# A change to a kernel

A Trainium2 kernel in raw Bass. Each change is traced through the code before it is run; then its result is given, and at the end why.

## The inputs

From the reference program:

~~~python
kernel_name = 'mk_seq_postln_d1_jaxref_r8_8f351b'
~~~

The reference program's inputs, by name, type and shape:

~~~text
L0_attn_x: float32 [8, 512, 128]
L0_attn_Wq: float32 [128, 1024]
L0_attn_Wk: float32 [128, 1024]
L0_attn_Wv: float32 [128, 1024]
L0_attn_Wo: float32 [1024, 128]
L0_attn_null_k: float32 [1, 16, 1, 64]
L0_attn_null_v: float32 [1, 16, 1, 64]
L0_attn_logit_scale: float32 [16]
L0_ffn_wg: float32 [32, 128]
L0_ffn_w1: float32 [32, 128, 128]
L0_ffn_w2: float32 [32, 128, 128]
L0_ffn_w3: float32 [32, 128, 128]
L0_ffn_sw1: float32 [128, 128]
L0_ffn_sw2: float32 [128, 128]
L0_ffn_sw3: float32 [128, 128]
~~~

## The kernel

This version passes the check below. Parts that the changes do not touch are left out, as marked.

~~~python
from contextlib import ExitStack
import concourse.bass as bass
from concourse import mybir
F32 = mybir.dt.float32
F16 = mybir.dt.float16
BF16 = mybir.dt.bfloat16
I32 = mybir.dt.int32
U32 = mybir.dt.uint32
ALU = mybir.AluOpType
ACT = mybir.ActivationFunctionType
AX = mybir.AxisListType.X
NB, T, C, H, D = 8, 512, 128, 16, 64
E, TOPK, NG = 32, 4, 8
N = NB * T
CAP = int(1.25 * N * TOPK / E)
NT = N // 128
ROW = 130
FAR = 1 << 20
EPS = 1e-5
NEG = -1e30
SPARE = 60000.0
OFF = [0, 512, 1024, 896]
LEN = [512, 384, 256, 128]
SEGS = [(0, 512, [0]), (512, 512, [1, 3]), (1024, 256, [2])]
BARE = (1, 2)
LM = 7
PBUF = 3
NVO_AT = 1
FR = 1024
F0 = 0
F1 = 0.85
HOLD = 4
KQ_AT = (-11, -10, -10, -9)
V_AT = (0, -1)
X_AT = (-24, -18, -4)
NULL_AT = 21
LATE = LM
NGP = 12
ND = 2
NE = E - ND
NA = 4
SHARED = -1
DENSE = ([(SHARED, b) for b in range(NB)] + [(d, b) for d in range(ND) for b in range(NB)]
         + [(ND + j, NB - 1) for j in range(NA)])
WEIGHTS = list(range(ND + NA))
SPLITS = [0, SHARED, *range(1, NA + ND)]
def set_of(d):
    return d if d == SHARED else NA + d if d < ND else d - ND
def expert(x_):
    return NE - 1 - x_
def before_in_batch(i):
    return max((k + 1 for k in range(i) if DENSE[k][1] == DENSE[i][1]), default=0)
PAUSES = (26, 12, 4, 9, 3, 5, 5, 7)
NH = 16 * NB
SPARE_AT = 0
EARLY = ((("max", 1, 2), ("pair", 1), ("project qk",), ("high qk",), ("max", 0, 1), ("copy qk",), ("place",),
# ... lines 57 to 59 left out
ORDER = (("max", 1, 2), ("take y",), ("place",), ("slow",), ("take y",), ("copy v",), ("project qk",), ("high p",),
# ... lines 61 to 77 left out
MAX_TILES = (((3, 0),), ((2, 0), (0, 384)))
class Count:
    def __init__(self, sem):
        self.sem, self.n = sem, 0
    def up(self, by=1):
        self.n += by
        return (self.sem, self.n)
class Line:
    def __init__(self, e):
        self.e, self.met = e, {}
    def wait_ge(self, sem, value):
        if sem is not None and self.met.get(sem.num, 0) < value:
            self.met[sem.num] = value
            self.e.wait_ge(sem, value)
def bank_for(half=None):
    return 7 if half is None else 6 + half
def columns(name, q, half=None):
    width = 128 if name in ("turn", "x1 turn", "r turn", "out") else 32
    if half is None:
        return slice(width * q, width * q + width)
    o = {"turn": 0, "out": 0, "r turn": 256, "x1 turn": 256, "gate": 0, "powers": 64, "places": 128}[name] + width * (q - 2 * half)
    return slice(o, o + width)
def span(half=None):
    return (0, 4) if half is None else (2 * half, 2 * half + 2)
def last_of(half):
    return half[0] if half else 1
def plan(count):
    steps, marks = [], {}
    c = {name: count(name) for name in (
        "c_x", "c_pm", "c_am", "c_dm", "c_st", "c_mx", "c_pj", "c_pv", "c_exp", "c_hc", "c_aj", "c_ttr",
# ... lines 108 to 111 left out
    def step(*what):
        steps.append(what)
    def mark(name, *key, by, n=1):
        marks[(name, *key)] = c[by].up(n)
    taken, clock, free_at, free = False, 0, 0, ()
    def pause(n):
        until = clock + n
        while clock < until:
            yield
    def take():
        nonlocal taken
        while taken or clock < free_at:
            yield
        taken = True
    def release(*keys):
        nonlocal taken, free, free_at
        taken, free_at, free = False, clock + HOLD, keys
    def gate_products():
        yield from take()
        step("nvo product", free)
        mark("nvo pe", 0, by="c_pm")
        yield
# ... lines 134 to 144 left out
    def x_transpose(b):
        if b:
# ... lines 147 to 152 left out
            mark("xh", b, by="c_xd", n=16)
            marks["xl", b] = marks["xh", b]
            return
        yield from take()
# ... lines 157 to 164 left out
    def null_scores(b):
        yield from take()
        step("null scores", b, free)
        mark("ns_pe", b, by="c_pm")
        yield
        step("null copy", b)
        mark("ns", b, by="c_dm")
        release(("ns", b))
        yield
    pj_free, pj_use, hold = [()] * 4, 0, {}
    vcopies = []
    def proj_qk(u, kind, pp):
        nonlocal pj_use
        k = pj_use % 2
        pj_use += 1
        step("project qk", u, kind, pp, k, pj_free[k])
        pj_free[k] = None
        mark("pj", u, kind, pp, by="c_pj")
        hold[u, kind, pp] = k
    def proj_qk_high(u, kind, pp):
        step("high qk", u, kind, pp, hold[u, kind, pp])
        mark("hi", u, kind, pp, by="c_aj")
        if kind == "q" and pp == 1:
            mark("qdma", u, by=f"c_q{u % 4}", n=32 if u < 3 else 64)
        if u < 3 and kind == "k" and pp == 1:
            mark("kdma", u, by=f"c_k{u}", n=32)
    bare = []
    def proj_qk_copy(u, kind, pp):
        k = hold[u, kind, pp]
        if u in BARE:
            step("bare qk", u, kind, pp, k, len(bare), bare[-6] if len(bare) > 5 else None)
            mark("bare", u, kind, pp, by="c_aj")
            mark("cp", u, kind, pp, by="c_lq")
# ... lines 198 to 203 left out
        if pp == 1:
# ... lines 205 to 208 left out
            elif u > 2:
                mark("kdma", u, by=f"c_k{u % 4}", n=96)
                marks["k2dma", u] = marks["kdma", u]
    def proj_v(u, half):
        nonlocal pj_use
        k = pj_use % 2
        pj_use += 1
        step("project v", u, half, k, pj_free[k])
        pj_free[k] = None
        mark("vproj", u, half, by="c_pj")
        vcopies.append((v_copy, (u, half, k)))
    def v_copy(u, half, k):
        step("copy v", u, half, k)
        mark("vh", u, half, by="c_aj")
        mark("vl", u, half, by="c_dj")
        pj_free[k] = (("vh", u, half), ("vl", u, half))
    mx_free, mx_base = {0: (("wqT", 0),), 1: (("wqT", 1),)}, {}
    def max_pair(n, part, base):
        mx_base[n, part] = base
        store = {0: st_free, 2: mx_free, 5: pj_free}[base]
        step("max pair", n, part, base, store[0] + store[1])
        mark("mx_pe", n, part, by="c_mx")
        store[0] = store[1] = None
    def max_bank(n, part):
        base = mx_base[n // 2 * 2, part]
        step("max", n, part, base)
        mark("mx", n, part, by="c_ttr", n=2 if part else 1)
        {0: st_free, 2: mx_free, 5: pj_free}[base][n % 2] = (("mx", n, part),)
# ... lines 237 to 257 left out
    def scores(n, seg):
        nonlocal st_use
        k = st_use % 2
        st_use += 1
        step("scores", n, seg, k, st_free[k])
        mark("st", n, seg, by="c_st")
        mark("exp", n, seg, by="c_exp")
        st_free[k] = (("exp", n, seg),)
    def high_p(n):
        step("high p", n)
        mark("hc", n, by="c_hc")
    def low_p(n):
        late = n >= NH - LATE
        step("late low p" if late else "low p", n)
        mark("lp", n, by="c_ll" if late else "c_lp")
    def values(n, qs):
        step("values", n, qs)
        mark("pv", n, by="c_pv")
    def take_y(n):
        step("take y 0", n)
        mark("y0", n, by="c_y")
        yield
        step("take y 1", n)
        mark("rd", n, by="c_y")
        yield
        step("take y 2", n)
        mark("y", n, by="c_y")
    def load_x(b):
        step("load x", b)
        mark("x_ld", b, by="c_x", n=16)
    def reload_x(b):
        step("reload x", b)
        mark("xr", b, by="c_xr", n=16)
    def unit_out(u):
# ... lines 292 to 312 left out
        yield from take()
        step("out product", u, 0, free)
        yield
        step("out product", u, 1, ())
        mark("wo", u, by="c_pm")
        yield
# ... lines 319 to 322 left out
    def finish(b, *half):
        whole = not half
        if whole:
            while ("xa", 4 * b + 3) not in marks:
                yield
        def wait(k):
            if whole:
                yield from pause(PAUSES[k])
            else:
                yield
        def bank():
            if whole:
                yield from take()
            else:
                yield
        def unlock(*keys):
            if whole:
                release(*keys)
        def dv(name, by="c_dv"):
            step(name, b, *half)
            mark(name, b, *half, by=by)
        def payload(h):
            step("payload", b, h)
            mark("payx", b, h, by="c_aj")
        def part(name, h):
            if whole or half == (h,):
                step(f"{name} {h}", b)
                mark(f"{name} {h}", b, by="c_dv")
# ... lines 351 to 435 left out
        if whole:
# ... lines 437 to 440 left out
            for h in (0, 1):
                for name in ("dest", "payw", "payi"):
                    marks[name, b, h] = marks[name, b]
    def last_unit():
        b, u = NB - 1, 4 * NB - 1
# ... lines 446 to 471 left out
            mark("xa", u, half, by="c_dm")
            yield
    ready, left = [], []
    def scatter():
        if not left and ready:
            b = ready.pop(0)
            left.extend((b, q, k) for q in range(4) for k in range(4))
        if left:
            b, q, k = left.pop(0)
            step("scatter", b, q, k)
            mark("scat", b, q // 2, by=("c_sc0", "c_sc")[q // 2], n=16)
    def fill_rows(i):
        step("fill", i)
        mark("filled", 0, by="c_fill", n=16)
    def x1_in(b):
        step("x1 split", b)
    def rows_in(x_):
        if x_ < NE:
            step("rows split", x_)
    def tell(*work):
        told = c["c_pe"].up()
        for k, (name, a) in enumerate(work):
            step(name, a, k == len(work) - 1)
            marks[name, a] = told
    def rows_out(x_):
        for k in range(5):
            step("rows out", x_, k)
    begun = []
    def hidden(x_):
        tell(("hidden", x_))
        step("silu", x_)
        step("times", x_)
    def piece_up():
        nonlocal piece
        if piece < len(DENSE):
            tell(("dense up", piece))
            step("dense silu", piece)
            step("dense times", piece)
            begun.append(piece)
            piece += 1
    def product(x_):
        ended = begun[:-1] if piece < len(DENSE) or len(begun) > 1 else begun[:]
        del begun[:len(ended)]
        for i in ended:
            tell(("dense down", i))
        tell(("product", x_))
        step("outs", x_)
        for i in ended:
            step("dense add", i)
        rows_out(x_)
    todo = {}
    def at(ms, fn, *args):
        todo.setdefault(ms, []).append((fn, args))
    for b in range(NB):
        o = 16 * b
        if b:
            at(o + X_AT[0], load_x, b)
        if b:
            at(o + X_AT[1] + (2 if b == 1 else 0), x_transpose, b)
        if b:
            at(o + X_AT[2], null_scores, b)
        at(o + 3, reload_x, b)
    for u in range(4 * NB):
        o = 4 * u
        ahead = KQ_AT if u != 2 else (-11, -11, -10, -9)
        if u:
            at(o + ahead[0], proj_qk, u, "k", 0)
# ... lines 539 to 547 left out
    def place(*more):
        nonlocal clock
        clock += 1
        for gens in (quick, outq, *more):
            tick(gens)
    def tick(gens):
        while gens:
            try:
                next(gens[0])
                return
            except StopIteration:
                gens.pop(0)
# ... lines 560 to 590 left out
    step("split v")
    step("u product")
    mark("u pe", 0, by="c_pm")
    step("u split")
# ... lines 595 to 599 left out
    for ms in range(-8, NH + 3):
# ... lines 601 to 605 left out
        def pick(*fns):
            return [t for t in mine if t[0] in fns]
        def run(jobs):
            for fn, args in jobs:
                fn(*args)
# ... lines 611 to 613 left out
        if ms == NH - 3:
# ... lines 615 to 618 left out
            for x_ in range(NA):
                step("load rows", x_)
        if (ms + LM - 4) % 4 == 0 and 0 <= (ms + LM - 4) // 4 < 4 * NB:
            while quick:
                place(slow)
# ... lines 624 to 633 left out
        for name, *args in EARLY[ms % 2] if ms < 0 else (ORDER, ORDER2, ORDER3, ORDER4)[ms % 4]:
            if name == "scores" and live:
                scores(ms, *args)
            elif name == "values" and ms == NH + 1:
                if ("yc", 4 * NB - 1, 0) not in marks:
                    next(last)
                values(ms - 2, args)
            elif name in ("pair", "max") and args[name == "max"] == 2 and (ms + LM) % 4 < 2:
                continue
            elif name == "pair" and mlive:
                part, *base = args
                max_pair((ms + LM) // 2 * 2, part, *(base or [0 if ms < 0 and len(mx_base) % 2 else 2]))
            elif name == "max" and mlive:
                max_bank((ms + LM) // 2 * 2 + args[0], args[1])
            elif name == "values" and vlive:
                values(ms - 2, args)
            elif name == "high p" and plive:
                high_p(ms - 1)
            elif name == "low p" and plive:
                low_p(ms - 1)
            elif name == "take y":
# ... lines 655 to 670 left out
        assert not ys
        if ms - 3 >= 0 and (ms - 3) % 4 == 3:
            u = (ms - 3) // 4
            if u < 4 * NB - 1:
# ... lines 675 to 677 left out
    while outq or slow:
        place(slow)
    if ready and not left:
        scatter()
    while len(left) > 4:
        scatter()
    halves = [finish(NB - 1, 0), finish(NB - 1, 1)]
    def upto(half, stage, part=None):
        key = (stage, NB - 1) if part else (stage, NB - 1, half)
        while key not in marks:
            next(halves[half])
    next(last)
# ... lines 690 to 701 left out
    upto(1, "payx")
    for half, gen in enumerate(halves):
        for _ in gen:
            pass
# ... lines 706 to 720 left out
    hidden(1)
    product(0)
    step("set split", 2)
    rows_in(3)
# ... lines 725 to 727 left out
    splits = SPLITS[5:]
    forms = list(range(len(WEIGHTS)))
    for x_ in range(1, NE):
        for y_ in range(NA, NA + 2) if x_ == 1 else (x_ + 4,) if x_ + 4 < NE else ():
            step("load rows", y_)
        rows_in(x_ + 3)
        if NA <= x_ + 3 < NE:
            step("ring split", x_ + 3)
        piece_up()
        product(x_)
        if x_ + 2 < NE:
            hidden(x_ + 2)
# ... lines 740 to 753 left out
    for b in range(NB):
        step("share add", 1, b)
    assert piece == len(DENSE) and not begun and not forms and not splits
    return steps, marks, {name: x.sem for name, x in c.items()}
def build(nc, x, Wq, Wk, Wv, Wo, null_k, null_v, logit_scale, wg, w1, w2, w3, sw1, sw2, sw3, out):
    with ExitStack() as ctx:
        program(nc, ctx, x, Wq, Wk, Wv, Wo, null_k, null_v, logit_scale, wg, w1, w2, w3, sw1, sw2, sw3, out)
def program(nc, ctx, x, Wq, Wk, Wv, Wo, null_k, null_v, logit_scale, wg, w1, w2, w3, sw1, sw2, sw3, out):
    def sb(name, shape, dt):
        return ctx.enter_context(nc.sbuf_tensor(name, shape, dt))
    def sem(name):
        return ctx.enter_context(nc.semaphore(name))
    xe = nc.dram_tensor("xe_rows", (E * CAP, ROW), F32, kind="Internal").ap()
    y4 = nc.dram_tensor("y_rows", (N * TOPK, C), F32, kind="Internal").ap()
# ... lines 768 to 771 left out
    KH = sb("KH", [128, 2, 512], F16)
    KL = sb("KL", [128, 2, 512], F16)
    QH = sb("QH", [128, 2, 512], F16)
    QL = sb("QL", [128, 2, 512], F16)
    VHF = sb("VH", [128, 2 * 4 * 4 * 65], F16)
    VH = VHF[:, :].rearrange("p (a b c d) -> p a b c d", a=2, b=4, c=4)
    VL = sb("VL", [128, 2, 4, 4, 64], F16)
    PF = sb("PF", [128, PBUF, 1280], F32)
    PH = sb("PH", [128, PBUF, 1280], F16)
    PL = sb("PL", [128, PBUF, 1280], F16)
    Y = sb("Y", [128, 2, 4, 256], F32)
    R = sb("R", [128, 2, 128], F32)
    BIG = sb("BIG", [128, 2816], F32)
    YT = BIG[:, 0:1024].rearrange("p (a n) -> p a n", a=2)
    RT = sb("RT", [128, 512], F32)
    WQH = sb("WQH", [128, 1024], F16)
    WQL = sb("WQL", [128, 1024], F16)
    WKH = sb("WKH", [128, 1024], F16)
    WKL = sb("WKL", [128, 1024], F16)
    WVH = sb("WVH", [128, 1024], F16)
    WVL = sb("WVL", [128, 1024], F16)
    UH = sb("UH", [128, 16], F16)
    UL = sb("UL", [128, 16], F16)
    WO = sb("WO", [128, 8, 128], F32)
    NVO = sb("NVO", [128, 128], F32)
    WGT = sb("WGT", [128, 32], F32)
    SW = sb("SW", [128, 3, 128], F32)
    X = sb("X", [128, 4, 128], F32)
    XR = sb("XR", [128, 4, 128], F32)
    XHL = sb("XHL", [128, 2, 1024], F16)
    X1 = sb("X1", [128, NT, 128], F32)
    X1T = sb("X1T", [128, 512], F32)
    PAY = sb("PAY", [128, 4, 4, ROW], F32)
    M0 = sb("M0", [128, 512], F32)
    JUNK = sb("JUNK", [128, 2, 512], F16)
    IDF = sb("IDF", [128, 128], F32)
    SPK = sb("SPK", [128, 128], F16)
    ID16 = sb("ID16", [128, 128], F16)
    LT = sb("LT", [128, 128], BF16)
    IDB = sb("IDB", [128, 128], BF16)
    LATER = sb("LATER", [128, 128], BF16)
    ONES = sb("ONES", [128, 128], BF16)
    MXV = sb("MXV", [128, 2, 4, 4, 4, 2], F32)
    NG16 = sb("NG16", [128, 2, 80], F16)
    NMD = sb("NMD", [128, 2, 4, 4], F32)
    PN = sb("PN", [128, 3, 4, 4], F32)
    MROW = sb("MROW", [4, 512], F16)
    D4 = sb("D4", [128, 2, 4], F32)
    RD = sb("RD", [128, 2, 4, 4], F32)
    XA = sb("XA", [128, 2, 4, 128], F32)
    ST6 = sb("ST6", [128, 4, 6], F32)
    MV = sb("MV", [128, 4, 2], F32)
    VE = sb("VE", [128, 4], F32)
    RS = sb("RS", [128, 4], F32)
    NME = sb("NME", [128, 4], F32)
    SH1 = sb("SH1", [128, 4], F32)
    MHALF = sb("MHALF", [128, 4], F32)
    IO32 = sb("IO32", [128, 32], F32)
    EACH = IO32[:, :].unsqueeze(1).broadcast_to((128, 4, 32))
    LG = sb("LG", [128, 4, 32], F32)
    LMX = sb("LMX", [128, 4], F32)
    EX = sb("EX", [128, 4, 32], F32)
    SM = sb("SM", [128, 4], F32)
    GM = sb("GM", [128, 4, 8], F32)
    G8 = sb("G8", [128, 4, 8], F32)
    DROP = sb("DROP", [128, 4, 8], F32)
    MS = sb("MS", [128, 4, 32], F32)
    V8 = sb("V8", [128, 4, 8], F32)
    I8 = sb("I8", [128, 4, 8], U32)
    IFA = sb("IFA", [128, NT, 4], F32)
    SW4 = sb("SW4", [128, 4], F32)
    SWE = sb("SWE", [128, 4], F32)
    RW = sb("RW", [128, 4], F32)
    OH = sb("OH", [128, 4, 4, 32], BF16)
    MASK = sb("MASK", [128, 4, 32], BF16)
    BASE = sb("BASE", [128, 2, 32], F32)
    POS = sb("POS", [128, 4, 32], F32)
    PO = sb("PO", [128, 4, 4, 32], F32)
    PK = sb("PK", [128, 4, 4], F32)
    OV = sb("OV", [128, 4, 4], F32)
    DF = sb("DF", [128, 4, 4], F32)
    DEST = sb("DEST", [128, 4, 4], I32)
    LS = sb("LS", [128, 3, 16], F32)
    SB2 = sb("SB2", [128, 3, 44], F32)
    KW = sb("KW", [128, NT, 4], F32)
    KP = sb("KP", [128, 2, NT, 4], F32)
    TOK = sb("TOK", [128, NT], F32)
    AH = sb("AH", [128, 4, 4, 4], BF16)
    AHS = sb("AHS", [128, 4, 4], F32)
    GATE = sb("GATE", [128, 8, 5], F32)
    PLACE = sb("PLACE", [128, 8, 5], I32)
    GW = sb("GW", [128, ND, NT], F32)
    GA = sb("GA", [128, NA, 4], F32)
    PS = ctx.enter_context(nc.psum_tensor("PS", [128, 8, 512], F32))
    XH, XL = XHL[:, :, 0:512], XHL[:, :, 512:1024]
    XS = BIG[:, 1024:1536].bitcast(F16)
    STG16 = BIG[0:16, 2560:2816]
    spare = BIG[:, 2048:2560]
    NKB, NVB = spare[:, 0:128], spare[:, 128:256]
    WGS = spare[0:32, 256:384]
    NKC = STG16[:, 0:256].rearrange("p (a b) -> p a b", a=2)
    steps, marks, s = plan(lambda name: Count(sem(name)))
    def at(*key):
        if key in marks:
            return marks[key]
        assert key[1] < 0, key
        return None, 0
# ... lines 879 to 884 left out
    HIGH = {"k": 1, "q": 2, "v": 3}
# ... lines 886 to 891 left out
    s_wsh, s_wsl, s_sil, s_hs, s_oc = (
        sem(n) for n in ("s_wsh", "s_wsl", "s_sil", "s_hs", "s_oc"))
# ... lines 894 to 899 left out
    LAST = 4 * NB - 1
    x_b = x.rearrange("b (q p) c -> b p q c", p=128)
    def parts_of(name, b, half=None):
        if b < NB - 1:
            return ((name, b),)
        return tuple((name, b, h) for h in (0, 1) if half in (None, h))
    pay_rows = PAY[:, :, :, :].rearrange("p a b r -> p (a b) r")
    STG = X1[:, :, :].rearrange("p a b -> p (a b)")
    wq_f, wk_f, wv_f = STG[:, 0:1024], STG[:, 1024:2048], STG[:, 2048:3072]
    wqs, wqT = BIG[:, 0:1024], BIG[:, 1024:2048]
    MISC = PS[:, 7, :]
# ... lines 911 to 914 left out
    def negated(u):
        return NG16[:, u % 2, 0:16].rearrange("p (q h) -> p q h", q=4)
    acc = PS[:, 4, 0:260].rearrange("p (q d) -> p q d", q=4)
    def ratios(b):
        return R[:, b % 2, 0:64].rearrange("p (q h) -> p q h", q=4)
    def null_of(u):
        b, g = divmod(u, 4)
        return MXV[:, b % 2, :, g, :, 1]
    def weights_of(kind):
        return {"k": (WKH, WKL), "q": (WQH, WQL), "v": (WVH, WVL)}[kind]
    def bare(j):
        return PF[:, j % 3, 512 * (j // 3 % 2):512 * (j // 3 % 2) + 512]
    def bank_of_proj(k):
        return PS[:, (5, 6, 0, 1)[k], :]
    def flat(t):
        return t[:, :, :, :, :].rearrange("p a b c d -> p (a b c d)").bitcast(F32)
    ph1, ph3, ph4, ph2 = flat(K1), flat(K2), flat(Q1), flat(Q2)
    X1TA = ph3.bitcast(F16).rearrange("p (b w n) -> p b w n", b=NB, w=2)
    EW = ph1[:, 0:1536].rearrange("p (s w n) -> p s w n", s=4, w=3)
    HS = ph1[:, 1536:2816].rearrange("p (s n) -> p s n", s=2)
    XS16 = ph1[:, 2816:4096].bitcast(F16).rearrange("p (s w n) -> p s w n", s=2, w=2)
    DSIL = PF[:, 2, 0:1024].rearrange("p (s n) -> p s n", s=2)
    DH = ph4[:, 3072:4096].rearrange("p (s n) -> p s n", s=2)
    XE = ph2[:, 0:3900].rearrange("p (s k r) -> p s k r", s=6, k=5)
    XT = PL[:, :, :].rearrange("p s (w n) -> p s w n", w=2)
    X1S = PH[:, :, 0:1024].rearrange("p s (w n) -> p s w n", w=2)
    SIL = Y[:, :, :, :].rearrange("p s a b -> p s (a b)")
    def rows_of(x_):
        o = 640 * ((x_ + 2) % 4)
        return BIG[:, o:o + 640].rearrange("p (k n) -> p k n", k=5)
    xe_e = xe.rearrange("(e k p) r -> e p k r", e=E, k=5)
    def words(t):
        return t.rearrange("p a n -> p (a n)").bitcast(F32) if len(t.shape) == 3 else t.bitcast(F32)
    def three_of(t):
        return t.rearrange("p (m n) -> p m n", m=3)
    def split_of(t):
        return t.bitcast(F16).rearrange("p (w n) -> p w n", w=2)
    kh, kl, qh, ql = words(KH[:, :, :]), words(KL[:, :, :]), words(QH[:, :, :]), words(QL[:, :, :])
    vh = VHF[:, :].bitcast(F32)
    wqh, wql, wkh, wkl = (words(t[:, :]) for t in (WQH, WQL, WKH, WKL))
    last_k, last_q = (("kdma", LAST),), (("qdma", LAST), ("rdma", LAST))
    def unit_done(u):
        return tuple(("st", 4 * u + 3, seg) for seg in range(3))
    all_done = (("pv", NH - 1), ("y", NH - 1))
    projected = tuple(("pj", LAST, kind, pp) for kind in "kq" for pp in range(2))
    SETS = ([(three_of(ph4[:, 640 * j:640 * j + 384]), split_of(ph4[:, 640 * j + 384:640 * j + 640]), unit_done(LAST - 1))
             for j in range(4)]
            + [(three_of(kh[:, 0:384]), split_of(kl[:, 0:256]), last_k),
               (three_of(qh[:, 0:384]), split_of(kl[:, 256:512]), last_k + last_q),
               (three_of(vh[:, 0:384]), split_of(vh[:, 384:640]), all_done),
               (three_of(wkh[:, 0:384]), split_of(ql[:, 0:256]), last_q + projected),
               (three_of(wkl[:, 0:384]), split_of(ql[:, 256:512]), last_q + projected)])
    EWS = [split_of(t[:, o:o + 256]) for t in (wqh, wql) for o in (0, 256)]
    SWS = JUNK[:, 0, :].rearrange("p (w n) -> p w n", w=2)
    PSF = PS[:, :, :].rearrange("p b n -> p (b n)")
    def out_of(k):
        return PS[:, 3 + k // 4, 128 * (k % 4):128 * (k % 4) + 128]
    def gate_of(d, n0, n1):
        return GW[:, d, n0:n1] if d < ND else GA[:, d - ND, n0 - NT + 4:n1 - NT + 4]
    def words_of(t, n):
        return [t[:, o:o + 512] for o in range(0, n, 512)]
    def flat32(t, n):
        return t[:, :, :].rearrange("p a b -> p (a b)").bitcast(F32)[:, 0:n]
    def flat_of(t):
        return t[:, :, :].rearrange("p a b -> p (a b)")
    EARLIER = (words_of(flat_of(PF), 2560) + words_of(flat32(PH, 1536), 1536)
               + words_of(PAY[:, :, :, :].rearrange("p a b r -> p (a b r)"), 2048) + words_of(words(XHL[:, :, :]), 1024)
               + words_of(VL[:, :, :, :, :].rearrange("p a b c d -> p (a b c d)").bitcast(F32), 1024))
    FINAL = [t[:, o:o + 1024] for t in (ph2, ph4) for o in range(0, 4096, 1024)]
    y4_s = y4.rearrange("(k b p f) c -> k b p (f c)", k=TOPK, b=NB, p=128)
    out_b = out.rearrange("b (q p) c -> b p q c", p=128)
    BANK = (0, 1, 2, 5, 6, 7, 3, 4, 0)
    def landed(k, b):
        return (l_y4[b], 16 * (k // 2) + 16) if k else (l_xa[b], 32)
    def share_of(k, b):
        return EARLIER[NB * k + b] if k < 2 else FINAL[b][:, 512 * (k - 2):512 * (k - 2) + 512]
    def sum_of(i):
        b, q0, q1 = parts[i]
        return PS[:, BANK[i], 128 * q0:128 * q1].rearrange("p (q c) -> p q c", c=128)
    def result_of(i):
        b, q0, q1 = parts[i]
        return ph1[:, 512 * b + 128 * q0:512 * b + 128 * q1].rearrange("p (q c) -> p q c", c=128)
    def stats(k3):
        t = SB2[:, k3, :]
        return (t[:, 0:24].rearrange("p (q s) -> p q s", q=4), t[:, 24:32].rearrange("p (q s) -> p q s", q=4),
                t[:, 32:36], t[:, 36:40], t[:, 40:44])
    parts = [(b, 0, 4) for b in range(NB - 1)] + [(NB - 1, 0, 2), (NB - 1, 2, 4)]
    def powers(*half):
        if not half:
            return EX[:, :, :]
        return PS[:, bank_for(*half), 64:128].rearrange("p (q e) -> p q e", e=32)
    def tensor(e):
        w = Line(e)
        def bank_free(keys):
            for key in keys:
                w.wait_ge(*at(*key))
        def three(out, halves, m, x_of, free):
            high, low = halves[:, 0, 128 * m:128 * m + 128], halves[:, 1, 128 * m:128 * m + 128]
            for o, n in free:
                e.matmul(out(o, n), high, x_of(0, o, n), start=True, stop=False)
                e.matmul(out(o, n), high, x_of(1, o, n), start=False, stop=False)
            for o, n in free:
                i = e.matmul(out(o, n), low, x_of(0, o, n), start=False, stop=True)
            return i
        def hidden(x_, tell):
            w.wait_ge(l_xt[x_ % 3], 16 * (x_ // 3 + 1))
            if x_ < NA:
                halves = SETS[x_][1]
                w.wait_ge(s_sh, SPLITS.index(x_) + 1)
                w.wait_ge(s_sl, SPLITS.index(x_) + 1)
            else:
                halves = EWS[(x_ - NA) % 4]
                w.wait_ge(s_wsh, x_ - NA + 1)
                w.wait_ge(s_wsl, x_ - NA + 1)
            w.wait_ge(s_sil, x_)
            w.wait_ge(s_hs, x_)
            if x_ == 0:
                for seg in range(3):
                    w.wait_ge(*at("exp", NH - 1, seg))
                    for n in (NH - 2, NH - 1):
                        w.wait_ge(*at("mx", n, seg))
            rows = lambda k, o, n: XT[:, x_ % 3, k, o:o + n]
            three(lambda o, n: PSF[:, o:o + n], halves, 0, rows, ((512, 128),))
            three(lambda o, n: PSF[:, 896 + o:896 + o + n], halves, 1, rows, ((0, 128),))
            three(lambda o, n: PSF[:, o:o + n], halves, 0, rows, ((0, 512),))
            i = three(lambda o, n: PSF[:, 896 + o:896 + o + n], halves, 1, rows, ((128, 512),))
            if tell:
                i.then_inc(s["c_pe"], 1)
        def product(x_, tell):
            if x_ < NA:
                w2_x = SETS[x_][0][:, 2, :]
                w.wait_ge(l_set[x_], 48)
            else:
                w2_x = EW[:, (x_ - NA) % 4, 2, :]
                w.wait_ge(l_w[(x_ - NA) % 4], 48 * ((x_ - NA) // 4 + 1))
            w.wait_ge(s_hs, x_ + 1)
            for tiles in (0, 1, 2, 3), (4,):
                w.wait_ge(s_oc, 5 * (x_ - 1) + tiles[-1] + 1)
                if x_ == 0 and tiles == (4,):
                    w.wait_ge(*at("y", NH - 1))
                for k in tiles:
                    i = e.matmul(out_of(k), HS[:, x_ % 2, k * 128:(k + 1) * 128], w2_x, start=True, stop=True)
            if tell:
                i.then_inc(s["c_pe"], 1)
        def up_weights(d):
            return SWS if d == SHARED else SETS[set_of(d)][1]
        def down_weights(d):
            return SW[:, 2, :] if d == SHARED else SETS[set_of(d)][0][:, 2, :]
        def dense_up(i, tell):
            d, b = DENSE[i]
            w.wait_ge(s_sh, SPLITS.index(set_of(d)) + 1)
            w.wait_ge(s_sl, SPLITS.index(set_of(d)) + 1)
            w.wait_ge(l_xa[b], 16)
            w.wait_ge(s_dh, i)
            if i == 0:
                w.wait_ge(*at("xa", LAST, "first"))
                for h in (0, 1):
                    w.wait_ge(*at(f"pick {h}", NB - 1))
            for m, bank in ((0, 5), (1, 6)):
                u = three(lambda o, n: PS[:, bank, 0:n], up_weights(d), m, lambda k, o, n: X1TA[:, b, k, :], ((0, 512),))
            if tell:
                u.then_inc(s["c_pe"], 1)
        def dense_down(i, tell):
            d, b = DENSE[i]
            if d == SHARED:
# ... lines 1080 to 1084 left out
            for q in range(4):
                p = e.matmul(PS[:, 7, q * 128:(q + 1) * 128], DH[:, i % 2, q * 128:(q + 1) * 128], down_weights(d),
                             start=True, stop=True)
            if tell:
                p.then_inc(s["c_pe"], 1)
        for name, *a in steps:
# ... lines 1091 to 1096 left out
            elif name == "wq turn":
# ... lines 1098 to 1103 left out
                i.then_inc(s["c_pm"], 1)
            elif name == "u product":
                w.wait_ge(*at("wqT", 0))
                w.wait_ge(*at("wqT", 1))
# ... lines 1108 to 1110 left out
                i.then_inc(s["c_pm"], 1)
            elif name == "nvo product":
                bank_free(a[-1])
                w.wait_ge(l_wo, 16)
# ... lines 1115 to 1129 left out
            elif name == "null scores":
# ... lines 1131 to 1136 left out
                for q in range(4):
                    t = slice(q * 128, (q + 1) * 128)
                    for j, (xx, uu) in enumerate(((XH, UH), (XL, UH), (XH, UL))):
                        i = e.matmul(MISC[:, q * 16:(q + 1) * 16], xx[:, b % 2, t], uu[:, :], start=(j == 0), stop=(j == 2))
                i.then_inc(s["c_pm"], 1)
            elif name == "project qk":
# ... lines 1143 to 1150 left out
                bank_free(free)
                for j, (ww, xx) in enumerate(((wh, XH), (wl, XH), (wh, XL))):
                    i = e.matmul(bank_of_proj(k), ww[:, cols], xx[:, b % 2, :], start=(j == 0), stop=(j == 2))
                i.then_inc(s["c_pj"], 1)
            elif name == "project v":
# ... lines 1156 to 1163 left out
                for q in range(2):
                    t = slice((2 * half + q) * 128, (2 * half + q + 1) * 128)
                    for j, (xx, ww) in enumerate(((XH, WVH), (XH, WVL), (XL, WVH))):
                        i = e.matmul(PS[:, 5 + k, q * 256:(q + 1) * 256], xx[:, b % 2, t], ww[:, cols],
                                     start=(j == 0), stop=(j == 2))
                i.then_inc(s["c_pj"], 1)
            elif name == "max pair":
# ... lines 1171 to 1176 left out
                if part == 2:
                    tiles = [(pp_, 1, 256 * pp_) for pp_ in range(2)]
                else:
                    tiles = [(pp, q, c0) for q, c0 in MAX_TILES[part]]
                for pp, q, c0 in tiles:
                    for ab in range(2):
                        rows = slice(64 * ab, 64 * ab + 64)
# ... lines 1184 to 1243 left out
            elif name == "r turn":
# ... lines 1245 to 1249 left out
                i.then_inc(s["c_pm"], 1)
            elif name == "out product":
                u, half, free = a
                b, g = divmod(u, 4)
# ... lines 1254 to 1322 left out
            elif name == "places":
# ... lines 1324 to 1333 left out
                for q in range(q0, q1):
                    for r in range(q + 1):
                        i = e.matmul(PS[:, bank, columns("places", q, *half)], LT[:, :] if r == q else ONES[:, :], MASK[:, r, :],
                                     start=(r == 0 and not half), stop=(r == q and (not half or q == q1 - 1)))
                if not half:
                    for r in range(q1):
                        i = e.matmul(PS[:, bank, 128:160], ONES[:, :], MASK[:, r, :], start=(r == 0), stop=(r == q1 - 1))
                i.then_inc(s["c_pm"], 1)
            elif name == "hidden":
                hidden(*a)
            elif name == "product":
                product(*a)
            elif name == "dense up":
                dense_up(*a)
            elif name == "dense down":
                dense_down(*a)
        def begin(i):
# ... lines 1351 to 1353 left out
            elif b == 3:
                w.wait_ge(s_dh, len(DENSE))
                w.wait_ge(s_dacc, len(DENSE))
            elif b == 6:
                w.wait_ge(s_oc, 5 * NE)
# ... lines 1359 to 1362 left out
        for i in range(NB):
            begin(i)
        for i, (b, q0, q1) in enumerate(parts):
            if i >= NB:
                begin(i)
            w.wait_ge(*landed(TOPK - 1, b))
            t = slice(128 * q0, 128 * q1)
            e.matmul(PS[:, BANK[i], t], IDF[:, :], share_of(2, b)[:, t], start=False, stop=False)
            e.matmul(PS[:, BANK[i], t], IDF[:, :], share_of(3, b)[:, t], start=False, stop=True).then_inc(s_xy, 1)
    def scalar(e):
        w = Line(e)
        def silu(x_):
            w.wait_ge(*at("hidden", x_))
            w.wait_ge(s_hs, x_ - 1)
            if x_ == 0:
                w.wait_ge(*at("yT", LAST - 1, 1))
            if x_ == 1:
                w.wait_ge(*at("yT", LAST, 2))
            e.activation(SIL[:, x_ % 2, 0:640], PSF[:, 0:640], ACT.Silu).then_inc(s_sil, 1)
        def outs(y_):
            w.wait_ge(s_gp, y_ + 1)
            w.wait_ge(s_ys[y_ % 4], 80 * (y_ // 4))
            if y_ == 0:
                w.wait_ge(*at("xh", NB - 1))
            if y_ == 2:
                w.wait_ge(*at("wo", LAST, 1))
            w.wait_ge(*at("product", y_))
            for k in range(5):
                e.activation(rows_of(y_)[:, k, :], out_of(k), ACT.Copy, scale=GATE[:, y_ % 8, k:k + 1]).then_inc(s_oc, 1)
        def high_weights(x_):
            r = x_ - NA
            w.wait_ge(l_w[r % 4], 48 * (r // 4 + 1))
            w.wait_ge(*at("hidden", x_ - 4 if r >= 4 else -1))
            for key in projected:
                w.wait_ge(*at(*key))
            e.activation(EWS[r % 4][:, 0, :], EW[:, r % 4, 0:2, :].rearrange("p m n -> p (m n)"), ACT.Copy).then_inc(s_wsh, 1)
        def high_set(j):
            if j == SHARED:
                w.wait_ge(l_sw, 48)
                w.wait_ge(*at("ng", LAST))
            else:
                w.wait_ge(l_set[j], 48)
                for key in SETS[j][2]:
                    w.wait_ge(*at(*key))
            t, halves = (SW, SWS) if j == SHARED else SETS[j][0:2]
            e.activation(halves[:, 0, :], t[:, 0:2, :].rearrange("p m n -> p (m n)"), ACT.Copy).then_inc(s_sh, 1)
        def dense_silu(i):
            w.wait_ge(*at("dense up", i))
            w.wait_ge(s_dh, i - 1)
            if i == 0:
                w.wait_ge(*at("lp", NH - 3))
            e.activation(DSIL[:, i % 2, :], PS[:, 5, :], ACT.Silu).then_inc(s_dsil, 1)
        for name, *a in steps:
# ... lines 1416 to 1578 left out
            elif name == "dense silu":
                dense_silu(*a)
        for i, (b, q0, q1) in enumerate(parts):
            _, _, _, rs, nb = stats(i % 3)
            w.wait_ge(s_nb, i + 1)
# ... lines 1584 to 1587 left out
    def vector(e):
# ... lines 1589 to 1592 left out
        def chosen(b):
            return IFA[:, 4 * b:4 * b + 4, :]
        def logits(*half):
            return PS[:, bank_for(*half), 0:64 if half else 128].rearrange("p (q e) -> p q e", e=32)
        def hot_mask(q):
            with nc.allow_low_precision(reason="sums of four zeros and ones, at most 1"):
                return e.tensor_reduce(MASK[:, q, :], OH[:, q, :, :].rearrange("p k e -> p e k"), AX, ALU.add)
        def low_weights(x_):
            r = x_ - NA
            w.wait_ge(s_wsh, r + 1)
            w.wait_ge(l_w[r % 4], 48 * (r // 4 + 1))
            w.wait_ge(*at("hidden", x_ - 4 if r >= 4 else -1))
            e.tensor_tensor(EWS[r % 4][:, 1, :], EW[:, r % 4, 0:2, :].rearrange("p m n -> p (m n)"), EWS[r % 4][:, 0, :],
                            ALU.subtract).then_inc(s_wsl, 1)
        def low_set(j):
            w.wait_ge(s_sh, SPLITS.index(j) + 1)
            w.wait_ge(*((l_sw, 48) if j == SHARED else (l_set[j], 48)))
            t, halves = (SW, SWS) if j == SHARED else SETS[j][0:2]
            e.tensor_tensor(halves[:, 1, :], t[:, 0:2, :].rearrange("p m n -> p (m n)"), halves[:, 0, :],
                            ALU.subtract).then_inc(s_sl, 1)
        def times(x_):
            w.wait_ge(*at("hidden", x_))
            w.wait_ge(s_sil, x_ + 1)
            w.wait_ge(*at("product", x_ - 2))
            if x_ == 0:
                for key in unit_done(LAST - 1):
                    w.wait_ge(*at(*key))
            e.tensor_tensor(HS[:, x_ % 2, :], PSF[:, 896:1536], SIL[:, x_ % 2, 0:640], ALU.mult).then_inc(s_hs, 1)
        def form_weights(k):
            d = WEIGHTS[k]
            for b in range(NB):
                for key in parts_of("kept", b) + parts_of("index float", b):
                    w.wait_ge(*at(*key))
            n0, number = (0, NE + d) if d < ND else (NT - 4, expert(d - ND))
            w.wait_ge(s_gw, k)
            e.scalar_tensor_tensor(out=KP[:, k % 2, n0:, :], in0=IFA[:, n0:, :], scalar=float(number), in1=KW[:, n0:, :],
                                   op0=ALU.is_equal, op1=ALU.mult).then_inc(s_kp, 1)
            w.wait_ge(s_kp, k + 1)
            e.tensor_reduce(gate_of(d, n0, NT), KP[:, k % 2, n0:, :], AX, ALU.add).then_inc(s_gw, 1)
        def dense_times(i):
            w.wait_ge(*at("dense up", i))
            w.wait_ge(s_dsil, i + 1)
            w.wait_ge(*at("dense down", i - 2))
            if i == 0:
                for key in unit_done(LAST):
                    w.wait_ge(*at(*key))
            e.tensor_tensor(DH[:, i % 2, :], PS[:, 6, :], DSIL[:, i % 2, :], ALU.mult).then_inc(s_dh, 1)
        def before_in_batch(i, b):
            return max((k + 1 for k in range(i) if DENSE[k][1] == b), default=0)
# ... lines 1642 to 1659 left out
        for name, *a in steps:
# ... lines 1661 to 1730 left out
            elif name == "max":
# ... lines 1732 to 1737 left out
                if part == 2:
                    tiles = [(pp_, 1, 256 * pp_) for pp_ in range(2)]
                else:
                    tiles = [(pp, q, c0) for q, c0 in MAX_TILES[part]]
                for pp, q, c0 in tiles:
                    width = 128 * (q + 1)
                    w.wait_ge(s["c_ttr"], n_ttr - 1)
# ... lines 1745 to 1922 left out
            elif name in ("hot mask 0", "hot mask 1"):
                b, = a
                h = int(name[-1])
                w.wait_ge(*at("one hot 0" if b == NB - 1 and h == 0 else "one hot 1", b))
                w.wait_ge(*at("pos", b - 1))
                for q in range(*span(h)):
# ... lines 1929 to 2049 left out
            elif name == "share add":
                k, b = a
                w.wait_ge(*landed(k, b))
                w.wait_ge(s_dacc, before_in_batch(len(DENSE), b))
                w.wait_ge(s_share, NB * (k - 1) + b + 1)
                x1b = X1[:, 4 * b:4 * b + 4, :].rearrange("p q c -> p (q c)")
# ... lines 2056 to 2084 left out
        def spare_rows(k):
            kt = K2[:, k, :, :, :].rearrange("p b c (i d) -> p (b c i) d", d=128)
            qt = Q2[:, k, :, :, :].rearrange("p b c (i d) -> p (b c i) d", d=128)
            e.affine_select(out=kt, in_=SPK[:, :].unsqueeze(1).broadcast_to((128, 16, 128)), compare_op=ALU.is_ge, fill=0.0,
                            base=0, pattern=[[0, 16], [0, 128]], channel_multiplier=0)
            e.affine_select(out=qt, in_=zeros.unsqueeze(1).broadcast_to((128, 16, 128)), compare_op=ALU.is_ge, fill=-SPARE,
                            base=0, pattern=[[0, 16], [1, 128]], channel_multiplier=-1).then_inc(s_k2, 1)
        def weigh(i):
            n = parts[i][2] - parts[i][1]
            _, _, ve, rs, _ = stats(i % 3)
            w.wait_ge(s_ve, i + 1)
            e.tensor_tensor(rs[:, 0:n], ve[:, 0:n], MHALF[:, 0:n], ALU.pow).then_inc(s_rs, 1)
# ... lines 2097 to 2193 left out
    def sync(e):
        w = Line(e)
        A, B = slice(0, 64), slice(64, 128)
        def rest_k(u):
            w.wait_ge(s_k2, u + 1)
            w.wait_ge(*at("cp", u, "k", 0))
            w.wait_ge(*at("cp", u, "k", 1))
            for dst, dp, ab, src in ((K1, B, 0, KL), (K1, A, 1, KL), (K2, A, 0, KH), (K2, A, 1, KH)):
                e.dma_start(dst[dp, u, ab, :, :].rearrange("p a t -> p (a t)"),
                            src[(A, B)[ab], :, :].rearrange("p a t -> p (a t)")).then_inc(s[f"c_k2{u}"], 16)
        def rest_q(u):
            for dp, ab in ((B, 0), (A, 1)):
                e.dma_start(Q1[dp, u, ab, :, :].rearrange("p a t -> p (a t)"),
                            QH[(A, B)[ab], :, :].rearrange("p a t -> p (a t)")).then_inc(s[f"c_r{u}"], 16)
        def load_ring(x_):
            r = x_ - NA
            if r < 4:
                for key in unit_done(LAST - 1):
                    w.wait_ge(*at(*key))
            else:
                w.wait_ge(*at("product", x_ - 4))
            for m, src in enumerate((w1, w3, w2)):
                e.dma_start(EW[:, r % 4, m, :], src[expert(x_)]).then_inc(l_w[r % 4], 16)
        def load_rows(x_):
            b = NB - 1 if x_ >= NA else NB - 2
            for key in unit_done(LAST - 1 if x_ < 4 else LAST):
                w.wait_ge(*at(*key))
            w.wait_ge(*at("scat", b, 0))
            w.wait_ge(*at("scat", b, 1))
            if x_ >= 6:
                w.wait_ge(s_rh, x_ - 5)
                w.wait_ge(s_rl, x_ - 5)
                w.wait_ge(s_gp, x_ - 5)
            e.dma_start(XE[:, x_ % 6, :, :], xe_e[expert(x_)]).then_inc(l_xe[x_ % 6], 16)
        for name, *a in steps:
# ... lines 2229 to 2264 left out
            elif name == "high qk" and a[1] == "q" and a[2] == 1:
# ... lines 2266 to 2269 left out
                A, B = slice(0, 64), slice(64, 128)
# ... lines 2271 to 2275 left out
            elif name == "high qk" and a[0] < 3 and a[1:3] == ["k", 1]:
# ... lines 2277 to 2279 left out
                A, B = slice(0, 64), slice(64, 128)
# ... lines 2281 to 2283 left out
            elif name in ("copy qk", "bare qk") and a[2] == 1:
# ... lines 2285 to 2298 left out
                A, B = slice(0, 64), slice(64, 128)
# ... lines 2300 to 2347 left out
        for k in (0, 1):
            for j in range(4):
                w.wait_ge(s_ys[j], 80 * len(range(j, NE - TOPK + 1 + k, 4)))
            for b in range(NB):
                e.dma_start(share_of(k, b), y4_s[k, b]).then_inc(landed(k, b)[0], 16)
        w.wait_ge(s_rh, NE)
        w.wait_ge(s_rl, NE)
        w.wait_ge(s_gp, NE)
        w.wait_ge(s_dacc, len(DENSE))
        for j in range(4):
            w.wait_ge(s_ys[j], 80 * len(range(j, NE, 4)))
        for b in range(NB):
            w.wait_ge(*landed(1, b))
# ... lines 2361 to 2368 left out
    def _(e):
        tensor(e)
    @block.scalar
    def _(e):
        scalar(e)
    @block.vector
    def _(e):
        vector(e)
    @block.gpsimd
    def _(e):
        gpsimd(e)
    @block.sync
    def _(e):
        sync(e)
_INS = ['L0_attn_x', 'L0_attn_Wq', 'L0_attn_Wk', 'L0_attn_Wv', 'L0_attn_Wo', 'L0_attn_null_k', 'L0_attn_null_v',
        'L0_attn_logit_scale', 'L0_ffn_wg', 'L0_ffn_w1', 'L0_ffn_w2', 'L0_ffn_w3', 'L0_ffn_sw1', 'L0_ffn_sw2',
        'L0_ffn_sw3']
def kernel(**inputs):
# ... lines 2387 to 2392 left out
    for name in _INS:
        a = _np.ascontiguousarray(inputs[name])
        arrays[f"in_{name}_dram"] = a
        args.append(nc.dram_tensor(f"in_{name}_dram", a.shape, _mybir.dt.from_np(a.dtype), kind="ExternalInput").ap())
    args.append(nc.dram_tensor("out_0_dram", (8, 512, 128), _mybir.dt.float32, kind="ExternalOutput").ap())
# ... lines 2398 to 2401 left out
~~~

## The check

Each version is built for the chip and then run in the instruction-level simulator with its race detector on. The run must end, and the outputs must be finite and agree with the reference within bounds. A version can fail by a data race, a semaphore race, a deadlock, NaN or inf, wrong values, a read of memory that it has not written, or a refusal by the build. The simulator fills memory that was never written with NaN and refuses most reads of bytes that still belong to an earlier tile.

## Change 1, to the kernel above

~~~diff
--- before.py
+++ after.py
@@ -490,9 +490,9 @@
             step("rows split", x_)
     def tell(*work):
         told = c["c_pe"].up()
-        for k, (name, a) in enumerate(work):
-            step(name, a, k == len(work) - 1)
-            marks[name, a] = told
+        for k, (name, *a) in enumerate(work):
+            step(name, *a, k == len(work) - 1)
+            marks[(name, *a)] = told
     def rows_out(x_):
         for k in range(5):
             step("rows out", x_, k)
@@ -514,7 +514,9 @@
         del begun[:len(ended)]
         for i in ended:
             tell(("dense down", i))
-        tell(("product", x_))
+        tell(("product", x_, 0))
+        tell(("product", x_, 1))
+        marks["product", x_] = marks["product", x_, 1]
         step("outs", x_)
         for i in ended:
             step("dense add", i)
@@ -968,7 +970,8 @@
     SWS = JUNK[:, 0, :].rearrange("p (w n) -> p w n", w=2)
     PSF = PS[:, :, :].rearrange("p b n -> p (b n)")
     def out_of(k):
-        return PS[:, 3 + k // 4, 128 * (k % 4):128 * (k % 4) + 128]
+        o = 128 * k if k < 2 else 128 * (k - 2)
+        return PS[:, 4 if k < 2 else 3, o:o + 128]
     def gate_of(d, n0, n1):
         return GW[:, d, n0:n1] if d < ND else GA[:, d - ND, n0 - NT + 4:n1 - NT + 4]
     def words_of(t, n):
@@ -1040,7 +1043,7 @@
             i = three(lambda o, n: PSF[:, 896 + o:896 + o + n], halves, 1, rows, ((128, 512),))
             if tell:
                 i.then_inc(s["c_pe"], 1)
-        def product(x_, tell):
+        def product(x_, part, tell):
             if x_ < NA:
                 w2_x = SETS[x_][0][:, 2, :]
                 w.wait_ge(l_set[x_], 48)
@@ -1048,9 +1051,9 @@
                 w2_x = EW[:, (x_ - NA) % 4, 2, :]
                 w.wait_ge(l_w[(x_ - NA) % 4], 48 * ((x_ - NA) // 4 + 1))
             w.wait_ge(s_hs, x_ + 1)
-            for tiles in (0, 1, 2, 3), (4,):
+            for tiles in ((0, 1),) if part == 0 else ((2, 3, 4),):
                 w.wait_ge(s_oc, 5 * (x_ - 1) + tiles[-1] + 1)
-                if x_ == 0 and tiles == (4,):
+                if x_ == 0 and part == 0:
                     w.wait_ge(*at("y", NH - 1))
                 for k in tiles:
                     i = e.matmul(out_of(k), HS[:, x_ % 2, k * 128:(k + 1) * 128], w2_x, start=True, stop=True)
@@ -1386,8 +1389,8 @@
                 w.wait_ge(*at("xh", NB - 1))
             if y_ == 2:
                 w.wait_ge(*at("wo", LAST, 1))
-            w.wait_ge(*at("product", y_))
             for k in range(5):
+                w.wait_ge(*at("product", y_, k // 2 if k < 2 else 1))
                 e.activation(rows_of(y_)[:, k, :], out_of(k), ACT.Copy, scale=GATE[:, y_ % 8, k:k + 1]).then_inc(s_oc, 1)
         def high_weights(x_):
             r = x_ - NA
~~~

### Trace

1. The hunks in order.
 - `tell`: work tuples may carry several arguments. The step and its mark use `(name, *a)`. Semaphore c_pe.
 - plan's `product`: two `tell` calls, parts 0 and 1, and an alias `marks["product", x_]`.
 - `out_of`: k = 0, 1 move to PSUM bank 4, columns 0-255. k = 2, 3, 4 go to bank 3, columns 0-383.
 - tensor's `product`: takes `part`. Tiles are (0, 1) or (2, 3, 4), with waits on s_oc, and the `y` wait for x_ = 0 moves to part 0.
 - `outs`: the wait on c_pe moves into the loop over k and is chosen by k.

2. `tell` for the old callers. `tell(("hidden", x_))` unpacks to name "hidden", a = [x_]. It emits `step("hidden", x_, True)` and `marks[("hidden", x_)]`, as before. The same holds for "dense up" and "dense down", and for a call with several pairs, where only the last gets True. `marks["hidden", x_]` and `marks[("hidden", x_)]` are one key.

3. The new calls. `tell(("product", 0, 0))` emits ("product", 0, 0, True), and `tensor` runs `product(*a)` with x_=0, part=0, tell=True. Three arguments match `product(x_, part, tell)`. Each `tell` does one `c["c_pe"].up()`, and each tensor part does one `i.then_inc(s["c_pe"], 1)`. If the count stood at p before the two product tells of x_, part 0 is marked p+1 and part 1 p+2. Later marks are drawn from the same counter, so "hidden" and the dense marks shift with it. No printed wait on c_pe uses a literal number.

4. Does the alias cover every old reader? `times` waits on `at("product", x_ - 2)` before overwriting HS[x_ % 2]. Both parts read that slot, and the alias holds the part 1 value, p+2. `load_ring` waits on `at("product", x_ - 4)` before reloading EW, whose w2 is read by both parts: again p+2. For x_ = 0 and 1 in `times`, key[1] is -2 or -1, so `at` returns (None, 0). Both readers remain protected.

5. Tile layout. k=0: bank 4, 0-127. k=1: bank 4, 128-255. k=2: o=0, bank 3, 0-127. k=3: 128-255. k=4: 256-383. No overlap, no bank crossing, and each output is [128,128] fp32. `hidden` writes PSF 0-639 and 896-1535, which is banks 0, 1 and 2. Dense work uses banks 5, 6 and 7. Banks 3 and 4 belong to the products in this phase.

6. Could a start=True matmul spoil a neighbouring tile? Each tile is one matmul with start and stop true. The Trainium skill's PSUM page says such a start clears written bits over the whole bank and not data. Tile 0's data survives tile 1's start, since nothing accumulates afterwards.

7. PE against ScalarE, first trip, x_=0. Part 0 waits s_oc ≥ -5+2 = -3, which is met, then writes bank 4. Part 1 waits s_oc ≥ 0, also met, then writes bank 3. `outs(0)` picks `k // 2 if k < 2 else 1`: k=0 gives 0, k=1 gives 0, and k=2, 3, 4 give 1. ScalarE reads bank 4 after the last matmul of part 0 has incremented c_pe. The tensor engine page says matmuls complete in program order, so tile 0 is complete as well. PE may then be writing bank 3 while ScalarE reads bank 4: different banks.

8. Middle trip, x_=10. Part 0 waits s_oc ≥ 45+2 = 47. Outs of 0-9 add up to 50, so 47 means k=0 and k=1 of outs(9) have completed. Bank 4 is then free, while ScalarE may still be reading k=2..4 of expert 9 in bank 3. Part 1 waits s_oc ≥ 45+5 = 50, so all of bank 3 has been read before tile 2 is written. ScalarE may by then read bank 4 for expert 10. Each bank has one user at a time.

9. Last trip, x_=29. Part 0 waits 142 and part 1 waits 145. outs(29) takes s_oc to 150 = 5*NE. `begin` waits `s_oc, 5 * NE` at b == 6, and BANK[6] is 3. BANK[7] is 4, begun later on the same queue. Both final sums wait for all reads of the tiles, whichever bank holds which tile.

10. Does bank 4 at x_=0 still hold attention data? `acc` is PS[:, 4, 0:260]. The new tiles cover columns 0-255, more than the old 0-127. Part 0 now has `if x_ == 0 and part == 0: w.wait_ge(*at("y", NH - 1))` before its first matmul. The wait moved along with the bank. `take y 2` is the last of three c_y steps on that accumulator. Its body is left out, as is that of `last_unit`; the printed `acc` use is guarded by this wait.

11. Bank 3 at x_=0: max pairs with base 2 plausibly use banks 2 and 3. `hidden(0)`, earlier on the PE queue, waits for `mx` of NH-2 and NH-1 for all three parts and for `exp` of NH-1. Product part 1 for x_=0 comes after that, and the old code already put tiles there under these waits.

12. Can the earlier `y` wait close a cycle? Formerly four bank 3 matmuls ran ahead of it, but their only signal came after tile 4. No other engine could see progress between them. Moving it withholds no signal that was available before. Part 1 of x_ waits for outs(x_-1), whose product waits need only parts 0 and 1 of x_-1, already issued. The old code also waited for 5*x_ before its last tile. No cycle.

13. Does ScalarE lose an ordering by starting k=0 before part 1 is complete? Part 1 repeats the l_set or l_w and s_hs waits of part 0 and adds only s_oc, ScalarE's own count. `outs` keeps s_gp, s_ys, `xh` and `wo` ahead of the loop. The writes to rows_of(y_) thus keep every external ordering they had, and the `y` wait sits in part 0, so it is still implied.

14. Semaphore use: c_pe is raised only by PE, in queue order, and ScalarE waits on monotone values p+1 then p+2. `Line` drops the repeated waits for k=1, 3 and 4. s_oc still rises once per k in order, so consumers of 5*y+k+1 see row k of rows_of(y_), whose layout is unchanged.

15. Values: `HS[:, x_ % 2, k*128:(k+1)*128]` is written to `out_of(k)`, and ScalarE reads the same `out_of(k)` with GATE column k. The pairing holds for all five tiles. No printed line outside `product` and `outs` uses `out_of`.

16. Weighing: no fault was found. The riskiest new access is part 0 of product x_ writing bank 4 while outs(x_-1) is still running. It is closed by `w.wait_ge(s_oc, 5 * (x_ - 1) + tiles[-1] + 1)`, with tiles 0 and 1 alone in bank 4. The remaining doubt is an unseen user of bank 4 in the last unit. The forecast is a pass.

Verdict before the run: it passes the check (chance of passing: 93 in 100).

### Result

The version passed the check.

## Why change 1 passed

A near version failed with a data race:

~~~text
PsumBankConflict: PSUM bank conflict (core 0): Activation READ(PS) and the earlier PE WRITE(PS) both use PSUM bank 3, partitions 0-31, and nothing orders them: the earlier instruction is PE instruction #8073 and engine Activation is only synchronized with PE instructions through #8071.
Prior Instruction I-9777 :  PE Matmult out=[dt.float32@PS_set+1920:[[4096, 128], [1, 128]]] in=[dt.float32@Q1_set+256:[[4096, 128], [1, 128]], dt.float32@K1_set+1920:[[4096, 128], [1, 128]]] start_tensor_calc=True stop_tensor_calc=True tile_size=(128, 128) tile_position=(0, 0) 
[cut]
~~~

From that version to this one:

~~~diff
--- before.py
+++ after.py
@@ -971,5 +971,6 @@
     PSF = PS[:, :, :].rearrange("p b n -> p (b n)")
     def out_of(k):
-        return PS[:, 3 + k // 4, 128 * (k % 4):128 * (k % 4) + 128]
+        o = 128 * k if k < 2 else 128 * (k - 2)
+        return PS[:, 4 if k < 2 else 3, o:o + 128]
     def gate_of(d, n0, n1):
         return GW[:, d, n0:n1] if d < ND else GA[:, d - ND, n0 - NT + 4:n1 - NT + 4]
@@ -1051,7 +1052,7 @@
                 w.wait_ge(l_w[(x_ - NA) % 4], 48 * ((x_ - NA) // 4 + 1))
             w.wait_ge(s_hs, x_ + 1)
-            for tiles in ((0, 1),) if part == 0 else ((2, 3), (4,)):
+            for tiles in ((0, 1),) if part == 0 else ((2, 3, 4),):
                 w.wait_ge(s_oc, 5 * (x_ - 1) + tiles[-1] + 1)
-                if x_ == 0 and tiles == (4,):
+                if x_ == 0 and part == 0:
                     w.wait_ge(*at("y", NH - 1))
                 for k in tiles:
~~~

`outs` may now start on tiles 0 and 1 while PE still works on the same expert. That is safe only if part 1 writes no bank that those reads use. `out_of` puts k = 0, 1 in bank 4 and k = 2, 3, 4 in bank 3. Against the previous expert, part 0 waits s_oc ≥ 5(x_-1)+2 and part 1 waits 5(x_-1)+5, so each bank has been fully read before it is rewritten. The attention data in bank 4 is covered by the `y` wait, now under `part == 0`.

The near version kept tiles 0-3 in bank 3 and only tile 4 in bank 4. After part 0's increment, Activation could read tile 0 or 1 while PE wrote tile 2 or 3 into the same bank. The message fits: PS+1920 is 1536+384, column 384 of bank 3, which is tile 3 there. K1+1920 is HS slot 0, tile 3, and Q1+256 is w2 of set 0, so x_ = 0. Activation was synchronized through #8071, likely tile 1's matmul, and #8073 is tile 3's. The read is likely that of tile 0 or 1; the printed part does not name it.

The deciding rule, from the message and the Trainium skill's PSUM page: two engines must be ordered per bank and quadrant, even at disjoint columns.

The trace in hindsight. The forecast was right. Steps 7 and 8 decided it: different banks within one expert, and s_oc thresholds 47 and 50 against the previous one at x_ = 10. Recounting gives the same values, as it does for 142, 145 and 150 in step 9. Step 11 guessed, with "plausibly", which banks base 2 uses, since the `max pair` addresses are left out. Step 10 rested on the left-out bodies of `take y 2` and `last_unit`. The pass settles both doubts for the simulator only; a chip was not run.

To carry over. When one completion signal for a group of PSUM tiles is split so that a reader can start earlier, check that the tiles still being written share no bank and quadrant with the tiles already released, and that each part's reuse wait covers every earlier reader of its bank.
